# A change to a kernel

A Trainium2 kernel in raw Bass. Each change is traced through the code before it is run; then its result is given, and at the end why.

## The inputs

The reference program's inputs, by name, type and shape:

~~~text
L0_attn_x: float32 [8, 1024, 256]
L0_attn_W_attn: float32 [768, 256]
L0_attn_b_attn: float32 [768]
L0_attn_W_proj: float32 [256, 256]
L0_attn_b_proj: float32 [256]
L0_attn_rel_emb: float32 [32, 16]
L0_ffn_in_proj_w: float32 [768, 256]
L0_ffn_in_proj_b: float32 [768]
L0_ffn_out_proj_w: float32 [256, 256]
L0_ffn_out_proj_b: float32 [256]
L0_ffn_ln1_g: float32 [256]
L0_ffn_ln1_b: float32 [256]
L0_ffn_ln2_g: float32 [256]
L0_ffn_ln2_b: float32 [256]
L0_ffn_wg: float32 [256, 8]
L0_ffn_w1: float32 [8, 256, 1024]
L0_ffn_b1: float32 [8, 1024]
L0_ffn_w2: float32 [8, 1024, 256]
L0_ffn_b2: float32 [8, 256]
~~~

## The kernel

This version passes the check below. Parts that the changes do not touch are left out, as marked.

~~~python
from contextlib import ExitStack
import numpy as np
import concourse.bass as bass
from concourse import mybir
F32 = mybir.dt.float32
BF16 = mybir.dt.bfloat16
I32 = mybir.dt.int32
U32 = mybir.dt.uint32
ALU = mybir.AluOpType
ACT = mybir.ActivationFunctionType
AX = mybir.AxisListType
P = 128
B, T, C = 8, 1024, 256
S = B * T
KB = C // P
TILES = S // P
GT = 4
GW = GT * P
NG = TILES // GT
EPS = 1e-5
FH = 4
# ... lines 22 to 25 left out
AH = 16
AD = C // AH
HG = 4
# ... lines 29 to 32 left out
def bucket_starts():
    half = NBUCKET // 2
    d = np.arange(2 * P)
    far = half + (np.log(np.maximum(d, half).astype(np.float32) / np.float32(half) + np.float32(1e-10))
# ... lines 37 to 39 left out
class Core:
    def __init__(self, nc, ctx):
        self.nc, self.ctx = nc, ctx
        self.ps = ctx.enter_context(nc.psum_tensor("banks", [P, 8, 512], F32))
        self.indirect = [ctx.enter_context(nc.semaphore(f"indirect{i}")) for i in range(8)]
    def keep(self, name, shape, dt=F32):
        return self.ctx.enter_context(self.nc.sbuf_tensor(name, shape, dt))
class Phase(ExitStack):
    def __init__(self, core, name):
        super().__init__()
        self.core, self.name, self.sems = core, name, []
    def sb(self, name, shape, dt=F32):
        return self.enter_context(self.core.nc.sbuf_tensor(f"{self.name}_{name}", shape, dt))
    def sem(self, name):
        sem = self.enter_context(self.core.nc.semaphore(f"{self.name}_{name}"))
        self.sems.append(sem)
        return sem
# ... lines 57 to 59 left out
    def _clear(self):
        for sem in self.sems:
            self.core.nc.gpsimd.sem_clear(sem)
        self.core.nc.all_engine_barrier()
def wait_apart(eng, sem, value):
    eng.wait_ge(sem, value)
# ... lines 66 to 77 left out
def under(g, k):
    return isinstance(g, int) and g < k
def over(ap, count, at):
    return ap.unsqueeze(at).to_broadcast(list(ap.shape[:at]) + [count] + list(ap.shape[at:]))
def prepare_constants(core, d, relrow, neard, neardT):
    nc = core.nc
    core.ident = core.keep("ident", [P, P])
    core.identb = core.keep("identb", [P, P], BF16)
    core.mask = core.keep("mask", [P, 4 * P], BF16)
    core.before = core.keep("before", [P, P])
    core.ones = core.keep("ones", [P, P])
    core.winT = core.keep("winT", [P, KB, 3 * C])
    core.woutT = core.keep("woutT", [P, KB, C])
    core.wattnT = core.keep("wattnT", [P, KB, 3 * C])
    core.wprojT = core.keep("wprojT", [P, KB, C])
    core.wg = core.keep("wg", [P, KB, NE])
    core.rows = {k: core.keep("row_" + k, [P, C]) for k in
                 ("ffn_v", "ffn_out", "ln1_g", "ln1_b", "ln2_g", "ln2_b", "attn_v", "proj")}
    core.ffn_qk_b = core.keep("ffn_qk_b", [P, 4])
    core.attn_qk_b = core.keep("attn_qk_b", [P, 4])
    core.mhalf = core.keep("mhalf", [P, GT])
    starts = bucket_starts()
    order = [(b, s) for b, s in enumerate(starts) if s is not None]
    with Phase(core, "const") as ph:
# ... lines 102 to 108 stand in the diff
        line = ph.sb("line", [AH, 2, 3 * P])
        zero = ph.sb("zero", [AH, P])
        col = ph.sb("col", [P, P], I32)
        coli = ph.sb("coli", [P, P], I32)
# ... lines 113 to 120 stand in the diff
        for m in range(2):
            jobs.append((6 + m, core.woutT, m * P))
        for m in range(6):
            jobs.append((8 + m, core.wattnT, m * P))
        for m in range(2):
            jobs.append((14 + m, core.wprojT, m * P))
        block = ph.block()
        @block.sync
        def _(sp):
            for k, (name, at, n) in enumerate((("L0_ffn_in_proj_w", 0, 6), ("L0_ffn_out_proj_w", 6, 2),
                                               ("L0_attn_W_attn", 8, 6), ("L0_attn_W_proj", 14, 2))):
                sp.dma_start(wraw[:, at:at + n, :], d[name].rearrange("(m p) c -> p m c", p=P)).then_inc(s_w, 16)
# ... lines 133 to 142 left out
            sp.wait_ge(s_linesb, 2)
            sp.dma_start(relrow, line[:, :, :]).then_inc(s_line, 16)
            sp.wait_ge(s_line, 16)
            for way in range(2):
                for h in range(AH):
                    src = bass.AP(tensor=relrow.tensor, offset=(h * 2 + way) * 3 * P, ap=[[1, P], [1, 2 * P]])
# ... lines 149 to 158 stand in the diff
            nc.gpsimd.memset(core.ident[:, :], 0.0).then_inc(s_pool, 1)
            nc.gpsimd.memset(core.ones[:, :], 1.0).then_inc(s_pool, 1)
            pool.wait_ge(s_pool, 2)
            nc.gpsimd.affine_select(out=core.ident[:, :], in_=core.ident[:, :], compare_op=ALU.not_equal, fill=1.0,
                                    base=0, pattern=[[-1, P]], channel_multiplier=1).then_inc(s_ident, 1)
            nc.gpsimd.affine_select(out=core.before[:, :], in_=core.ones[:, :], compare_op=ALU.is_gt, fill=0.0,
                                    base=0, pattern=[[1, P]], channel_multiplier=-1).then_inc(s_pool, 1)
            nc.gpsimd.iota(col[:, :], pattern=[[1, P]], base=P, channel_multiplier=-1).then_inc(s_ident, 1)
            nc.gpsimd.memset(flip[:, :], 0.0).then_inc(s_pool, 1)
            pool.wait_ge(s_pool, 4)
# ... lines 169 to 178 stand in the diff
            def link(ins):
                n[0] += 1
                ins.then_inc(s_dve, 1)
                dve.wait_ge(s_dve, n[0])
            link(nc.vector.memset(zero[:, :], 0.0))
            dve.wait_ge(s_emb, 48)
            link(nc.vector.tensor_scalar(rel[:, :], embT[:, :], -1.0, embT[:, NBUCKET - 1:NBUCKET], ALU.mult, ALU.add))
            for j, (b, lo) in enumerate(order):
                hi = order[j + 1][1] if j + 1 < len(order) else 2 * P
                w, at = hi - lo, 2 * P - hi
                while w:
                    step = min(w, P)
                    nc.vector.tensor_scalar(line[:, 0, at:at + step], zero[:, 0:step], rel[:, b:b + 1], None, ALU.add)
                    at, w = at + step, w - step
                w, at = hi - lo + (hi == 2 * P), P - 1 + lo
                while w:
                    step = min(w, P)
                    nc.vector.tensor_scalar(line[:, 1, at:at + step], zero[:, 0:step], rel[:, b:b + 1], None, ALU.add)
                    at, w = at + step, w - step
            nc.vector.memset(line[:, 1, 0:P - 1], BIG).then_inc(s_linesb, 1)
            nc.vector.memset(line[:, 0, 2 * P:3 * P], BIG).then_inc(s_linesb, 1)
            dve.wait_ge(s_ident, 2)
            link(nc.vector.tensor_copy(core.identb[:, :], core.ident[:, :]))
            link(nc.vector.tensor_scalar(coli[:, :], col[:, :], 15, None, ALU.bitwise_and))
            link(nc.vector.tensor_copy(colf[:, :], coli[:, :]))
            for h in range(FH):
                link(nc.vector.tensor_scalar(core.mask[:, h * P:(h + 1) * P], colf[:, :], 1.0, -BIG, ALU.min, ALU.mult))
# ... lines 206 to 208 left out
            for i, (_, dst, at) in enumerate(jobs):
                dve.wait_ge(s_tps, i + 1)
                nc.vector.tensor_copy(dst[:, :, at:at + P],
                                      core.ps[:, i % 4, 0:KB * P].rearrange("p (k c) -> p k c", k=KB)).then_inc(s_tsb, 1)
            for i in range(len(jobs), len(jobs) + AH):
                dve.wait_ge(s_tps, i + 1)
# ... lines 215 to 234 stand in the diff
            pe.wait_ge(s_w, 64)
            for i, (slot, _, _) in enumerate(jobs):
                if i >= 4:
                    pe.wait_ge(s_tsb, i - 3)
                for k in range(KB):
                    mm = nc.tensor.transpose(core.ps[:, i % 4, k * P:(k + 1) * P], wraw[:, slot, k * P:(k + 1) * P],
                                             core.ident[:, :])
                mm.then_inc(s_tps, 1)
            pe.wait_ge(s_flip, 1)
            pe.wait_ge(s_near, 32 * AH)
            for i in range(len(jobs), len(jobs) + AH):
                pe.wait_ge(s_tsb, i - 3)
                h = 2 * (i - len(jobs))
                nc.tensor.matmul(core.ps[:, i % 4, :], flip[:, :], hankel[:, h:h + 2, :], start=True,
                                 stop=True).then_inc(s_tps, 1)
def prepare_experts(core, d, w12d, b12d):
    nc = core.nc
    FB = FF // P
    with Phase(core, "experts") as ph:
        w12 = ph.sb("w12", [P, KB, NE * C])
        b12 = ph.sb("b12", [P, NE * C])
        s_kept = ph.sem("kept")
# ... lines 257 to 262 left out
        s_w = [ph.sem("w0"), ph.sem("w1")]
        s_b2, s_b1, s_tps, s_tsb, s_w12ps, s_w12sb, s_b1w, s_b12ps, s_b12sb = (
            ph.sem(x) for x in ("b2", "b1", "tps", "tsb", "w12ps", "w12sb", "b1w", "b12ps", "b12sb"))
        block = ph.block()
        @block.sync
        def _(sp):
            sp.dma_start(b2r[:, :], row_bcast(d["L0_ffn_b2"].rearrange("e c -> (e c)"), NE * C)).then_inc(s_b2, 16)
            def body(e, u):
                if not under(e, 2):
                    sp.wait_ge(s_b12ps, e - 1)
                sp.dma_start(w1[:, u, :, :], d["L0_ffn_w1"][bass.ds(e, 1), :, :].rearrange(
                    "o (k p) f -> p (o k) f", p=P)).then_inc(s_w[u], 16)
                sp.dma_start(w2[:, u, :, :], d["L0_ffn_w2"][bass.ds(e, 1), :, :].rearrange(
                    "o (k p) c -> p (o k) c", p=P)).then_inc(s_w[u], 16)
            with nc.allow_non_contiguous_dma("small transposed loads"):
                for e in range(NE):
                    sp.dma_start(b1T[:, e, :], d["L0_ffn_b1"][e, :].rearrange("(k p) -> p k", p=P)).then_inc(s_b1, 16)
            groups(sp, NE, 2, 0, body)
            sp.wait_ge(s_w12sb, NE)
            sp.dma_start(w12d, w12[:, :, :].rearrange("p k c -> p (k c)")).then_inc(s_kept, 16)
            sp.wait_ge(s_b12sb, NE)
            sp.dma_start(b12d, b12[:, :]).then_inc(s_kept, 16)
            sp.wait_ge(s_kept, 32)
        @block.tensor
        def _(pe):
            def body(e, u):
                half = e // 2 if isinstance(e, int) else None
                pe.wait_ge(s_w[u], (e - u) * 16 + 32)
                for q in range(4):
                    if not under(e, 1):
                        pe.wait_ge(s_tsb, e * 4 - 3 + q)
                    for fb in range(2 * q, 2 * q + 2):
                        for k in range(KB):
                            at = (fb % 2 * KB + k) * P
                            mm = nc.tensor.transpose(core.ps[:, q, at:at + P], w1[:, u, k, fb * P:(fb + 1) * P],
                                                     core.ident[:, :])
                    mm.then_inc(s_tps, 1)
                pe.wait_ge(s_tsb, e * 4 + 4)
# ... lines 301 to 315 left out
        def copy_w1T(eng, copy, e, q):
            eng.wait_ge(s_tps, e * 4 + q + 1)
            if not under(e, 1):
                eng.wait_ge(s_w12ps, e)
            copy(w1T[:, 2 * q:2 * q + 2, :], core.ps[:, q, :].rearrange("p (f c) -> p f c", f=2)).then_inc(s_tsb, 1)
        @block.scalar
        def _(act):
            def body(e, u):
                act.wait_ge(s_w12ps, e + 1)
                nc.scalar.copy(w12[:, :, bass.ds(e * C, C)],
                               core.ps[:, 4, :].rearrange("p (k c) -> p k c", k=KB)).then_inc(s_w12sb, 1)
            groups(act, NE, 2, 0, body)
        @block.vector
        def _(dve):
            dve.wait_ge(s_b1, 16 * NE)
            dve.wait_ge(s_b2, 16)
            def body(e, u):
                if not under(e, 1):
                    dve.wait_ge(s_b12ps, e)
                nc.vector.tensor_copy(b1w[:, :, :], b1T[:, bass.ds(e, 1), :].rearrange("p o f -> p (o f)")
                                      .unsqueeze(2).to_broadcast([P, FB, P])).then_inc(s_b1w, 1)
                for q in range(4):
                    copy_w1T(dve, nc.vector.tensor_copy, e, q)
                dve.wait_ge(s_b12ps, e + 1)
                nc.vector.tensor_tensor(b12[:, bass.ds(e * C, C)], core.ps[:, 5, 0:C], b2r[:, bass.ds(e * C, C)],
                                        ALU.add).then_inc(s_b12sb, 1)
            groups(dve, NE, 2, 0, body)
def ffn_attention(core, name, x, y1d, logits):
# ... lines 344 to 346 left out
    with Phase(core, name) as ph:
# ... lines 348 to 354 left out
        probT = ph.sb("probT", [P, FH * P])
# ... lines 356 to 361 left out
        rinv = ph.sb("rinv", [P, 2, FH])
# ... lines 363 to 372 left out
        bank = [core.ps[:, i, :] for i in range(8)]
# ... lines 374 to 376 left out
        block = ph.block()
        @block.sync
        def _(sp):
            def store(n, u):
                sp.wait_ge(s_y1, n + 1)
                sp.dma_start(y1g[:, bass.ds(n * GT * C, GT * C)], y1[:, u, :, :].rearrange(
                    "p t c -> p (t c)")).then_inc(s_store[u], 16)
            def body(n, u):
                if not under(n, 2):
                    sp.wait_ge(s_xres, n - 1)
                    sp.wait_ge(s_xTps, 2 * n - 2)
                sp.dma_start(xin[:, u, :, :].rearrange("p t c -> p (t c)"),
                             xg[:, bass.ds(n * GT * C, GT * C)]).then_inc(s_load[u], 16)
                if not under(n, 3):
                    store(n - 3, 1 - u)
            groups(sp, NG, 4, 0, body)
            for n in range(NG - 3, NG):
                store(n, n % 2)
            for u in range(2):
                sp.wait_ge(s_store[u], 16 * (NG // 2))
        @block.tensor
        def _(pe):
# ... lines 399 to 442 left out
            def scores(n, u, t):
# ... lines 444 to 448 left out
                nc.tensor.matmul(bank[SC[t % 2]], core.identb[:, :], core.mask[:, :], start=True, stop=False,
                                 skip_group_check=True)
                for h in range(FH):
                    mm = nc.tensor.matmul(bank[SC[t % 2]][:, h * P:(h + 1) * P], qT[:, u, h // 2, t * P:(t + 1) * P],
                                          kT[:, u, h, t * P:(t + 1) * P], start=False, stop=(h == FH - 1),
                                          skip_group_check=True)
# ... lines 455 to 555 left out
        def _(act):
            def exps(n, t):
                act.wait_ge(s_negm, 4 * n + t + 1)
                for h in range(FH):
                    ins = nc.scalar.activation(prob[:, t % 2, h, :], bank[SC[t % 2]][:, h * P:(h + 1) * P], ACT.Exp,
                                               bias=negm[:, t % 2, h:h + 1], scale=1.0,
# ... lines 562 to 571 left out
            def k_out(n, u, j):
                act.wait_ge(s_qkps, 4 * n + j + 1)
                for a in range(2):
                    r = slice(a * FD, (a + 1) * FD)
                    ins = nc.scalar.activation(kT[r, u, 2 * (j - 2) + a, :], bank[QK][r, :], ACT.Identity,
                                               bias=core.ffn_qk_b[r, j:j + 1], scale=1.0)
# ... lines 578 to 763 left out
def route(core, name, logits, slot, gate):
    nc = core.nc
    with Phase(core, name) as ph:
# ... lines 767 to 778 left out
        s_dve, s_iota, s_dif, s_ex, s_rt, s_base, s_drt, s_dbase = (ph.sem(x) for x in (
            "dve", "iota", "dif", "ex", "rt", "base", "drt", "dbase"))
        bank = [core.ps[:, i, :] for i in range(8)]
        block = ph.block()
        @block.gpsimd
        def _(pool):
            nc.gpsimd.iota(ei[:, :], pattern=[[1, NE]], base=0, channel_multiplier=0).then_inc(s_iota, 1)
        @block.scalar
        def _(act):
            act.wait_ge(s_dif, 1)
            nc.scalar.activation(ex[:, :, :], dif[:, :, :], ACT.Exp).then_inc(s_ex, 1)
        @block.tensor
        def _(pe):
            pe.wait_ge(s_rt, 1)
            nc.tensor.matmul(bank[0][:, 0:NE], core.before[:, :], rowtot[:, 0:NE], start=True, stop=True)
            nc.tensor.matmul(bank[1][:, 0:NE], core.ones[:, :], rowtot[:, 0:NE], start=True, stop=True).then_inc(s_base, 1)
            pe.wait_ge(s_drt, 1)
            nc.tensor.matmul(bank[2][:, 0:1], core.before[:, :], rowtot[:, NE:NE + 1], start=True, stop=True).then_inc(s_dbase, 1)
# ... lines 797 to 864 left out
        block = ph.block()
        @block.sync
        def _(sp):
            for n in range(NG):
                if n >= RING:
                    sp.wait_ge(s_sent[n % RING], base + 16 * GT * (n // RING))
                sp.dma_start(ring[:, n % RING, :, :].rearrange("p t c -> p (t c)"),
                             y1g[:, n * GT * C:(n + 1) * GT * C]).then_inc(s_load[n % RING], 16)
        @block.gpsimd
        def _(pool):
            for n in range(NG):
                pool.wait_ge(s_load[n % RING], 16 * (n // RING + 1))
                for t in range(GT):
                    i = n * GT + t
                    pool.indirect_dma_start(disp, bass.IndirectOffsetOnAxis(ap=slot[:, i:i + 1], axis=0),
                                            ring[:, n % RING, t, :], None).then_inc(s_sent[n % RING], 16)
            for r in range(RING):
                pool.wait_ge(s_sent[r], base + 16 * TILES // RING)
def experts(core, name, disp, zd, w12d, b12d):
    nc = core.nc
    with Phase(core, name) as ph:
# ... lines 886 to 893 left out
        s_tps, s_tsb0, s_tsb1, s_zps, s_zsb = (ph.sem(x) for x in ("tps", "tsb0", "tsb1", "zps", "zsb"))
        bank = [core.ps[:, i, :] for i in range(8)]
        rows = disp.rearrange("(g p t) c -> g p (t c)", p=P, t=GT)
        outs = zd.rearrange("(g p t) c -> g p (t c)", p=P, t=GT)
        block = ph.block()
        @block.sync
        def _(sp):
            def body(n, u):
                if not under(n, 2):
                    sp.wait_ge(s_tps, 2 * (n - 1))
                if under(n, 1):
                    sp.dma_start(w12[:, :, :].rearrange("p k c -> p (k c)"), w12d).then_inc(s_w, 16)
                    sp.dma_start(b12[:, :], b12d).then_inc(s_w, 16)
                sp.dma_start(xs[:, u, :, :].rearrange("p t c -> p (t c)"), rows[bass.ds(n, 1), :, :].rearrange(
                    "o p c -> p (o c)")).then_inc(s_load[u], 16)
            groups(sp, NG, 2, 0, body)
# ... lines 910 to 942 left out
        def _(act):
            def xT_out(n, u):
                act.wait_ge(s_tps, 2 * n + 1)
                nc.scalar.copy(xT[:, u, 0, :], bank[2 * u]).then_inc(s_tsb0, 1)
            xT_out(0, 0)
            def body(n, u):
                if not (isinstance(n, int) and n == NG - 1):
                    xT_out(n + 1, 1 - u)
                act.wait_ge(s_zsb, 2 * n + 2)
                act.dma_start(outs[bass.ds(n, 1), :, :].rearrange("o p c -> p (o c)"),
                              z[:, u, :, :].rearrange("p t c -> p (t c)")).then_inc(s_store[u], 16)
            groups(act, NG, 2, 2, body)
            for u in range(2):
                act.wait_ge(s_store[u], 16 * (NG // 2))
# ... lines 957 to 975 left out
def combine(core, name, x, y1d, zd, out, slot, gate, base):
# ... lines 977 to 979 left out
    with Phase(core, name) as ph:
# ... lines 981 to 985 left out
        mv, ve, rs, nb = (ph.sb(n, s) for n, s in (("mv", [P, 2, GT, 2]), ("ve", [P, 2, GT]),
# ... lines 987 to 993 left out
        block = ph.block()
# ... lines 995 to 1041 left out
        def _(act):
            def root(n, r):
                act.wait_ge(s_ve, n + 1)
                nc.scalar.activation(ve[:, r % 2, :], ve[:, r % 2, :], ACT.Sqrt).then_inc(s_sd, 1)
            root(0, 0)
            def body(n, r):
                if not (isinstance(n, int) and n == NG - 1):
                    root(n + 1, r + 1)
                act.wait_ge(s_rs, n + 1)
                for t in range(GT):
                    ins = nc.scalar.activation(res[:, r, t, :], res[:, r, t, :], ACT.Identity,
                                               bias=nb[:, r % 2, t:t + 1], scale=rs[:, r % 2, t:t + 1])
                ins.then_inc(s_norm, 1)
            quads(act, body)
# ... lines 1056 to 1106 left out
def attention_qkv(core, x, qd, kd, vall):
    nc = core.nc
    rows = x.rearrange("(g t p) c -> g p t c", p=P, t=GT)
    with Phase(core, "qkv") as ph:
# ... lines 1111 to 1113 left out
        part = ph.sb("part", [P, 4, 3, GW], BF16)
# ... lines 1115 to 1117 left out
        (s_xst, s_xmv, s_xve, s_xrs, s_xn, s_tps, s_tsb0, s_tsb1, s_qkps, s_f, s_hi, s_r, s_mid, s_lo, s_vps, s_vsb) = (
            ph.sem(x) for x in ("xst", "xmv", "xve", "xrs", "xn", "tps", "tsb0", "tsb1", "qkps", "f", "hi", "r",
                                "mid", "lo", "vps", "vsb"))
        bank = [core.ps[:, i, :] for i in range(8)]
# ... lines 1122 to 1124 left out
        block = ph.block()
# ... lines 1126 to 1180 left out
        def _(act):
# ... lines 1182 to 1184 left out
            def high(n, j):
# ... lines 1186 to 1188 left out
                nc.scalar.copy(part[:, j, 0, :], f[:, j, :]).then_inc(s_hi, 1)
            def middle(n, j):
                act.wait_ge(s_r, 4 * n + j + 1)
                nc.scalar.copy(part[:, j, 1, :], f[:, j, :]).then_inc(s_mid, 1)
# ... lines 1193 to 1206 left out
        def _(dve):
            def x_stats(n, u):
# ... lines 1209 to 1217 left out
                nc.vector.tensor_scalar(xve[:, :], xmv[:, :, 1], EPS, None, ALU.add).then_inc(s_xve, 1)
# ... lines 1219 to 1224 left out
            def value(n, j):
# ... lines 1226 to 1228 left out
                nc.vector.tensor_scalar(f[:, j, :], bank[QK[j]], core.attn_qk_b[:, j:j + 1],
                                        -(AD ** -0.5) if j < 2 else 1.0, ALU.add, ALU.mult).then_inc(s_f, 1)
            def rest(n, j):
                dve.wait_ge(s_hi, 4 * n + j + 1)
                nc.vector.tensor_tensor(f[:, j, :], f[:, j, :], part[:, j, 0, :], ALU.subtract).then_inc(s_r, 1)
            def xT_out(n, u):
                dve.wait_ge(s_tps, 2 * n + 2)
                nc.vector.tensor_copy(xT[:, u, 1, :], bank[1]).then_inc(s_tsb1, 1)
            def v_out(n, u, h):
                dve.wait_ge(s_vps, 2 * n + h + 1)
                j = u * GT + 2 * h
                nc.vector.tensor_tensor(
# ... lines 1241 to 1243 left out
                    ALU.add).then_inc(s_vsb, 1)
# ... lines 1245 to 1268 left out
        def _(pool):
            def x_rstd(n):
                pool.wait_ge(s_xve, n + 1)
                nc.gpsimd.tensor_tensor(xrs[:, :], xve[:, :], core.mhalf[:, :], ALU.pow).then_inc(s_xrs, 1)
            x_rstd(0)
            x_rstd(1)
            def body(n, u):
                for j in range(4):
                    pool.wait_ge(s_mid, 4 * n + j + 1)
                    nc.gpsimd.tensor_tensor(part[:, j, 2, :], f[:, j, :], part[:, j, 1, :], ALU.subtract).then_inc(s_lo, 1)
                if exist(n)[1]:
                    x_rstd(n + 2)
            groups(pool, NG, 2, 2, body)
# ... lines 1282 to 1284 left out
def triples(eng, count, lo, hi, body):
    for g in range(lo):
        body(g, g % 3)
    with eng.Fori(lo // 3, (count - hi) // 3) as it:
        for u in range(3):
            body(it * 3 + u, u)
    for g in range(count - hi, count):
        body(g, g % 3)
# ... lines 1293 to 1302 stand in the diff
    HALF = QB // 2
    HW = HALF * P
    K6 = len(Q_PARTS) * AD
    KROWS = K6 + LOW_PARTS
    STEPS = QB * HG
    GROUPS = key_major_tiles()
    NGR = len(GROUPS)
    TILES_OF = [len(g) for g in GROUPS]
    FIRST = [sum(TILES_OF[:g]) for g in range(NGR + 1)]
# ... lines 1312 to 1325 stand in the diff
    whole = sum(map(slot_cost, range(NT))) / sum(map(step_cost, range(STEPS)))
    ends = [sum(slot_cost(q) for q in range(t + 1)) for t in range(NT)]
    slot_of = [next((t for t in range(NT) if ends[t] > whole * sum(step_cost(q) for q in range(s)) - 1e-9), NT - 1)
               for s in range(STEPS)]
    STEPS_AT = [[s for s in range(STEPS) if slot_of[s] == t] for t in range(NT)]
    LOW_AT = [slot_of[STEPS // 2 - 1], NT - 1]
    PV_AT = {FIRST[g + 1] + 1: g for g in range(NGR - 1)}
    COPY_AT = [FIRST[HALF1 + 1] - 1, FIRST[1] - 1]
    TURN_AT = [FIRST[HALF1 + 1] + 2, FIRST[1] + 2]
    FIN_AT = [TURN_AT[0] + 2, TURN_AT[1] + 2]
    with Phase(core, "attn") as ph:
# ... lines 1337 to 1343 stand in the diff
        low = ph.sb("low", [P, 2, 32])
        lowT = ph.sb("lowT", [P, 2, 32])
        lowr = ph.sb("lowr", [P, 2, 32])
        lowp = ph.sb("lowp", [P, 2, 3, 32], BF16)
        rinv = ph.sb("rinv", [P, 2, HALF, HG])
        s_load = [ph.sem(f"load{i}") for i in range(3)]
        s_bT = [ph.sem(f"bT{i}") for i in range(3)]
        s_near = [ph.sem(f"near{hh}") for hh in range(HG)]
        s_part = [ph.sem("part0"), ph.sem("part1")]
# ... lines 1353 to 1361 stand in the diff
        obank = [core.ps[:, 6, :], core.ps[:, 7, :]]
        def after(n, u):
            return n + 1, (u + 1) % 3
        def before(n, u):
            return n - 1, (u + 2) % 3
        def last(n):
            return isinstance(n, int) and n == NU - 1
        block = ph.block()
        @block.sync
        def _(sp):
            def load(n, u):
                if not under(n, 3):
                    sp.wait_ge(s_ST, NT * (n - 2))
                for r, a in enumerate(Q_PARTS):
                    for half in range(2):
                        sp.dma_start(qst[r * AD:(r + 1) * AD, u, half, :, :],
                                     qd[bass.ds(n * HG * AD, HG * AD), a, half * HW:(half + 1) * HW].rearrange(
                                         "(h d) t -> d h t", d=AD)).then_inc(s_load[u], 16)
                for r, a in enumerate(K_PARTS):
                    sp.dma_start(kst[r * AD:(r + 1) * AD, u, :, :],
# ... lines 1382 to 1388 stand in the diff
                for hh in range(HG):
                    if not under(n, 1):
                        sp.wait_ge(s_low, STEPS * (n - 1) + STEPS // 2 + (hh + 1) * HALF)
                    sp.dma_start(bias[:, hh, T - 2 * P:T], neard[bass.ds(n % NHG * HG + hh, 1), :, :].rearrange(
                        "h p k -> p (h k)")).then_inc(s_near[hh], 16)
            def rows(n, u, half):
                sp.wait_ge(s_part[half], n + 1)
                for quad in range(4):
                    sp.dma_start(lowd[bass.ds(n * 2 + half, 1), :, :].rearrange(
                        "o s (c q r) -> o q c s r", q=4, r=32)[:, quad, :, :, :].rearrange("o c s r -> (o c) s r"),
                        lowp[quad * 32:quad * 32 + HALF * HG, half, :, :]).then_inc(s_lowd[half], 16)
                sp.wait_ge(s_lowd[half], 64 * n + 64)
                sp.dma_start(qst[K6:KROWS, u, half, :, :].rearrange("s h t -> s (h t)"),
# ... lines 1402 to 1404 left out
            near(0)
# ... lines 1406 to 1409 left out
            def body(n, u):
# ... lines 1411 to 1414 left out
                if not (isinstance(n, int) and n + 2 >= NU):
                    near(n + 2)
                if not last(n):
                    rows(*after(n, u), 1)
            triples(sp, NU, 3, 2, body)
        @block.tensor
        def _(pe):
            def scores(n, u, s):
                half, hh, ii = step(s)
                if s == 0:
                    pe.wait_ge(s_load[u], (n - u) * (LOADS // 3) + LOADS)
                if not (under(n, 1) and s < 2):
                    pe.wait_ge(s_low, STEPS * n + s - 1)
                w = (half * HALF + ii + 1) * P
                for a in range(0, w, 512):
                    e = min(w, a + 512)
                    mm = nc.tensor.matmul(score[s % 2][:, a:e], qst[0:K6, u, half, hh, ii * P:(ii + 1) * P],
# ... lines 1432 to 1459 stand in the diff
                pe.wait_ge(s_exp, NT * n + FIRST[g + 1])
                half = GROUPS[g][0][0]
                if g == 0:
                    pe.wait_ge(s_vb, n + 1)
                if g in (0, HALF1) and not under(n, 1):
                    pe.wait_ge(s_fin[half], n)
# ... lines 1466 to 1479 stand in the diff
                for ii in range(HALF):
# ... lines 1481 to 1486 stand in the diff
            def body(n, u):
                for t in range(NT):
                    tile(n, u, t)
                    if not last(n):
                        for s in STEPS_AT[t]:
                            scores(*after(n, u), s)
# ... lines 1493 to 1496 left out
                    if t == TURN_AT[0]:
                        turn_back(n, 0)
                    if t == TURN_AT[1] and not under(n, 1):
                        turn_back(n - 1, 1)
            triples(pe, NU, 3, 2, body)
            weigh_v(NU - 1, (NU - 1) % 3, NGR - 1)
# ... lines 1503 to 1516 stand in the diff
                    act.wait_ge(s_Y, 2 * n + half)
                nc.scalar.copy(oT[:, :], obank[half]).then_inc(s_Osb, 1)
            def body(n, u):
                for t in range(NT):
                    exps(n, u, t)
                    if t == COPY_AT[0]:
# ... lines 1523 to 1528 stand in the diff
        def _(dve):
            def minimum(n, s):
                half, hh, ii = step(s)
                i = half * HALF + ii
                if s < HALF * HG and ii == 0:
                    dve.wait_ge(s_near[hh], 16 * n + 16)
                wait_apart(dve, s_S, STEPS * n + s + 1)
                w = (i + 1) * P
                part = score[s % 2][:, 0:w]
                c = hh * HALF + ii
                nc.vector.tensor_tensor_reduce(out=part, in0=part, in1=bias[:, hh, T - w:T], scale=1.0,
                                               scalar=BIG, op0=ALU.add, op1=ALU.min,
                                               accum_out=low[:, half, c:c + 1]).then_inc(s_low, 1)
            def turn_low(n, half):
                dve.wait_ge(s_low, STEPS * n + STEPS // 2 * (half + 1))
                if not under(n, 1):
                    dve.wait_ge(s_part[half], n)
                nc.vector.transpose(lowT[:, half, :], low[:, half, :]).then_inc(s_lowT, 1)
            def finish(n, half):
                dve.wait_ge(s_Y, 2 * n + half + 1)
                turned = obank[half].rearrange("p (i h d) -> p i h d", i=HALF, h=HG)
                nc.vector.reciprocal(rinv[:, half, :, :], turned[:, :, :, AD]).then_inc(s_rinv, 1)
                dve.wait_ge(s_rinv, 2 * n + half + 1)
                nc.vector.tensor_tensor(
# ... lines 1553 to 1555 left out
                    over(rinv[:, half, :, :].rearrange("p i h -> p (i h)"), AD, 2), ALU.mult).then_inc(s_fin[half], 1)
            nc.vector.memset(bias[:, :, 0:T - 2 * P], 0.0).then_inc(s_bz, 1)
            nc.vector.memset(low[:, :, :], 0.0).then_inc(s_lz, 1)
            dve.wait_ge(s_bz, 1)
            dve.wait_ge(s_lz, 1)
# ... lines 1561 to 1580 left out
        def _(pool):
            def values(n, u):
                if not under(n, 3):
                    pool.wait_ge(s_PV, NGR * (n - 2))
                nc.gpsimd.tensor_copy(vb[:, u, :, :, 0:AD], vall[:, bass.ds(n, 1), :, :].rearrange(
                    "p o j (h d) -> p (o j) h d", h=HG)).then_inc(s_vb, 1)
            def parts(n, half):
                count = 6 * n + 3 * half
                wait_apart(pool, s_lowT, 2 * n + half + 1)
                if not under(n, 1):
                    wait_apart(pool, s_lowd[half], 64 * n)
                nc.gpsimd.tensor_copy(lowp[:, half, 0, :], lowT[:, half, :]).then_inc(s_chain, 1)
                wait_apart(pool, s_chain, count + 1)
                nc.gpsimd.tensor_tensor(lowr[:, half, :], lowT[:, half, :], lowp[:, half, 0, :],
                                        ALU.subtract).then_inc(s_chain, 1)
                wait_apart(pool, s_chain, count + 2)
                nc.gpsimd.tensor_copy(lowp[:, half, 1, :], lowr[:, half, :]).then_inc(s_chain, 1)
                wait_apart(pool, s_chain, count + 3)
                nc.gpsimd.tensor_tensor(lowp[:, half, 2, :], lowr[:, half, :], lowp[:, half, 1, :],
                                        ALU.subtract).then_inc(s_part[half], 1)
            nc.gpsimd.memset(vb[:, :, :, :, :], 0.0).then_inc(s_vz, 1)
            pool.wait_ge(s_vz, 1)
            nc.gpsimd.memset(vb[:, :, :, :, AD:AD + 1], 1.0).then_inc(s_vz, 1)
            pool.wait_ge(s_vz, 2)
            nc.gpsimd.memset(kst[K6:KROWS, :, :, :], -1.0).then_inc(s_one, 1)
            pool.wait_ge(s_one, 1)
# ... lines 1607 to 1615 left out
def attention_out(core, x, vall, out):
    nc = core.nc
    rows, outs = (a.rearrange("(g t p) c -> g p t c", p=P, t=GT) for a in (x, out))
    with Phase(core, "proj") as ph:
# ... lines 1620 to 1622 left out
        s_load = [ph.sem("load0"), ph.sem("load1")]
        s_store = [ph.sem("store0"), ph.sem("store1")]
        s_y, s_xb, s_tps, s_tsb0, s_tsb1, s_ops, s_osb = (ph.sem(x) for x in (
            "y", "xb", "tps", "tsb0", "tsb1", "ops", "osb"))
        bank = [core.ps[:, i, :] for i in range(8)]
        block = ph.block()
        @block.sync
        def _(sp):
            def body(n, u):
                if not under(n, 2):
                    sp.wait_ge(s_store[u], (n - u) * 8)
                sp.dma_start(xr[:, u, :, :], rows[bass.ds(n, 1), :, :, :].rearrange(
                    "o p t c -> p (o t) c")).then_inc(s_load[u], 16)
            groups(sp, NG, 2, 0, body)
        @block.gpsimd
        def _(pool):
            def body(n, u):
                if not under(n, 2):
                    pool.wait_ge(s_tps, 2 * (n - 1))
                nc.gpsimd.tensor_copy(y[:, u, :, :].rearrange("p t (g d) -> p t g d", g=NHG),
                                      vall[:, bass.ds((n - u) * 2, NHG), u * GT:(u + 1) * GT, :].rearrange(
                                          "p g t d -> p t g d")).then_inc(s_y, 1)
            groups(pool, NG, 2, 0, body)
        @block.tensor
        def _(pe):
            def transposes(n, u):
# ... lines 1649 to 1652 left out
                for k in range(KB):
# ... lines 1654 to 1656 left out
                    mm.then_inc(s_tps, 1)
# ... lines 1658 to 1674 left out
        def _(act):
            def yT_out(n, u):
                act.wait_ge(s_tps, 2 * n + 1)
                nc.scalar.copy(yT[:, u, 0, :], bank[2 * u]).then_inc(s_tsb0, 1)
            yT_out(0, 0)
            def body(n, u):
                if not (isinstance(n, int) and n == NG - 1):
                    yT_out(n + 1, 1 - u)
                act.wait_ge(s_osb, 2 * n + 2)
                act.dma_start(outs[bass.ds(n, 1), :, :, :].rearrange("o p t c -> p (o t) c"),
                              xr[:, u, :, :]).then_inc(s_store[u], 16)
            groups(act, NG, 2, 2, body)
            for u in range(2):
                act.wait_ge(s_store[u], 16 * (NG // 2))
        @block.vector
        def _(dve):
            def yT_out(n, u):
                dve.wait_ge(s_tps, 2 * n + 2)
                nc.vector.tensor_copy(yT[:, u, 1, :], bank[2 * u + 1]).then_inc(s_tsb1, 1)
            yT_out(0, 0)
            def body(n, u):
# ... lines 1696 to 1698 left out
                nc.vector.tensor_tensor(xr[:, u, :, :], xr[:, u, :, :], over(core.rows["proj"][:, :], GT, 1),
                                        ALU.add).then_inc(s_xb, 1)
                dve.wait_ge(s_xb, n + 1)
                for h in range(2):
                    dve.wait_ge(s_ops, 2 * n + h + 1)
                    nc.vector.tensor_tensor(xr[:, u, 2 * h:2 * h + 2, :],
                                            bank[4 + h].rearrange("p (t c) -> p t c", t=2),
                                            xr[:, u, 2 * h:2 * h + 2, :], ALU.add).then_inc(s_osb, 1)
# ... lines 1707 to 1717 left out
def macaron(nc, d, out):
    def scratch(name, shape, dt=F32):
        return nc.dram_tensor(name, shape, dt, kind="Internal").ap()
    x = d["L0_attn_x"].rearrange("b t c -> (b t) c")
    y = out.rearrange("b t c -> (b t) c")
    x1, x2, y1d, disp, zd = (scratch(n, (S, C)) for n in ("x1", "x2", "y1d", "disp", "zd"))
    w12d, b12d = scratch("w12d", (P, KB * NE * C)), scratch("b12d", (P, NE * C))
# ... lines 1725 to 1731 stand in the diff
        prepare_constants(core, d, relrow, neard, neardT)
        prepare_experts(core, d, w12d, b12d)
        ffn(core, "ffn1", x, y1d, disp, zd, w12d, b12d, x1, 0)
        with Phase(core, "attention") as ph:
            vall = ph.sb("vall", [P, B * NHG, QB, HG * AD])
            attention_qkv(core, x1, qd, kd, vall)
            attention_core(core, qd, kd, neard, neardT, lowd, vall)
# ... lines 1739 to 1761 left out
~~~

## The check

Each version is built for the chip and then run in the instruction-level simulator with its race detector on. The run must end, and the outputs must be finite and agree with the reference within bounds. A version can fail by a data race, a semaphore race, a deadlock, NaN or inf, wrong values, a read of memory that it has not written, or a refusal by the build. The simulator fills memory that was never written with NaN and refuses most reads of bytes that still belong to an earlier tile.

## Change 1, to the kernel above

~~~diff
--- before.py
+++ after.py
@@ -102,7 +102,6 @@
         wraw = ph.sb("wraw", [P, 16, C])
         hankel = ph.sb("hankel", [P, 2 * AH, 2 * P])
         toeplitz = ph.sb("toeplitz", [P, 2 * AH, 2 * P])
-        split = ph.sb("split", [P, AH, 3, 2 * P], BF16)
         flip = ph.sb("flip", [P, P])
         embT = ph.sb("embT", [AH, NBUCKET])
         rel = ph.sb("rel", [AH, NBUCKET])
@@ -113,8 +112,8 @@
         colf = ph.sb("colf", [P, P])
         s_w, s_emb, s_rows, s_line, s_near, s_neard, s_flip = (
             ph.sem(x) for x in ("w", "emb", "rows", "line", "near", "neard", "flip"))
-        s_pool, s_dve, s_ident, s_tps, s_tsb, s_linesb, s_hi, s_rest, s_mid, s_split = (
-            ph.sem(x) for x in ("pool", "dve", "ident", "tps", "tsb", "linesb", "hi", "rest", "mid", "split"))
+        s_pool, s_dve, s_ident, s_tps, s_tsb, s_linesb = (
+            ph.sem(x) for x in ("pool", "dve", "ident", "tps", "tsb", "linesb"))
         jobs = []
         for m in range(6):
             jobs.append((m, core.winT, m * P))
@@ -149,10 +148,11 @@
                     sp.dma_start(hankel[:, way * AH + h, :], src).then_inc(s_near, 16)
             sp.wait_ge(s_tsb, len(jobs) + AH // 2)
             sp.dma_start(neard.rearrange("h p k -> p h k"), toeplitz[:, 0:AH, :]).then_inc(s_neard, 16)
-            sp.wait_ge(s_split, AH // 2)
-            sp.dma_start(neardT.rearrange("h p k -> p h k"), split[:, :, :, :].rearrange("p h a c -> p h (a c)")
-                         ).then_inc(s_neard, 16)
-            sp.wait_ge(s_neard, 32)
+            sp.wait_ge(s_tsb, len(jobs) + AH)
+            for at, w in ((0, 2 * P), (2 * P, P)):
+                sp.dma_start(neardT[:, :, at:at + w].rearrange("h p k -> p h k"), toeplitz[:, AH:2 * AH, 0:w]
+                             ).then_inc(s_neard, 16)
+            sp.wait_ge(s_neard, 48)
             sp.wait_ge(s_rows, 16 * 9)
         @block.gpsimd
         def _(pool):
@@ -169,10 +169,6 @@
             nc.gpsimd.affine_select(out=flip[:, :], in_=flip[:, :], compare_op=ALU.not_equal, fill=1.0,
                                     base=1 - P, pattern=[[1, P]], channel_multiplier=1).then_inc(s_flip, 1)
             nc.gpsimd.memset(core.mhalf[:, :], -0.5).then_inc(s_pool, 1)
-            for i in range(AH // 2):
-                pool.wait_ge(s_mid, i + 1)
-                nc.gpsimd.tensor_tensor(split[:, 2 * i:2 * i + 2, 2, :], toeplitz[:, AH + 2 * i:AH + 2 * i + 2, :],
-                                        split[:, 2 * i:2 * i + 2, 1, :], ALU.subtract).then_inc(s_split, 1)
         @block.vector
         def _(dve):
             n = [0]
@@ -215,20 +211,6 @@
                 h = 2 * (i - len(jobs))
                 nc.vector.tensor_copy(toeplitz[:, h:h + 2, :], core.ps[:, i % 4, :].rearrange(
                     "p (h k) -> p h k", h=2)).then_inc(s_tsb, 1)
-            for i in range(AH // 2):
-                dve.wait_ge(s_hi, i + 1)
-                far = toeplitz[:, AH + 2 * i:AH + 2 * i + 2, :]
-                nc.vector.tensor_tensor(far, far, split[:, 2 * i:2 * i + 2, 0, :], ALU.subtract).then_inc(s_rest, 1)
-        @block.scalar
-        def _(act):
-            for i in range(AH // 2):
-                act.wait_ge(s_tsb, len(jobs) + AH // 2 + i + 1)
-                nc.scalar.copy(split[:, 2 * i:2 * i + 2, 0, :], toeplitz[:, AH + 2 * i:AH + 2 * i + 2, :]
-                               ).then_inc(s_hi, 1)
-            for i in range(AH // 2):
-                act.wait_ge(s_rest, i + 1)
-                nc.scalar.copy(split[:, 2 * i:2 * i + 2, 1, :], toeplitz[:, AH + 2 * i:AH + 2 * i + 2, :]
-                               ).then_inc(s_mid, 1)
         @block.tensor
         def _(pe):
             pe.wait_ge(s_ident, 1)
@@ -1293,10 +1275,21 @@
 def key_major_tiles():
     half = QB // 2
     heads, pairs = [(h,) for h in range(HG)], [(h, h + 1) for h in range(0, HG, 2)]
-    shapes = ([(0, [(0, 0, 4)], heads), (0, [(1, 1, 3), (3, 3, 1)], heads), (0, [(2, 2, 2)], pairs)]
-              + [(1, [(j, half, 4)], heads) for j in range(half + 1)]
-              + [(1, [(5, 5, 3), (7, 7, 1)], heads), (1, [(6, 6, 2)], pairs)])
-    return [[(a, [(h, *p) for h in hs for p in pieces]) for hs in of] for a, pieces, of in shapes]
+    far = [(1, False, [(j, half, 4)], heads) for j in range(3)]
+    shapes = [(0, True, [(0, 0, 2), (1, 1, 2)], heads),
+              (0, False, [(0, 2, 2), (1, 3, 1)], None),
+              (0, True, [(2, 2, 2), (3, 3, 1)], heads),
+              far[0],
+              (1, True, [(4, 4, 2), (5, 5, 2)], heads),
+              far[1],
+              (1, True, [(6, 6, 2), (7, 7, 1), (3, 4, 1)], heads),
+              far[2],
+              (1, False, [(3, 5, 3), (5, 7, 1)], heads),
+              (1, False, [(4, 6, 2)], pairs)]
+    a, b = shapes[1][2]
+    thirds = [[(0, *a), (0, *b), (1, *b)], [(1, *a), (2, *a)], [(2, *b), (3, *a), (3, *b)]]
+    return [[(part, near, [(h, *p) for h in hs for p in pieces]) for hs in of] if of else
+            [(part, near, third) for third in thirds] for part, near, pieces, of in shapes]
 def attention_core(core, qd, kd, neard, neardT, lowd, vall):
     nc = core.nc
     NU = B * NHG
@@ -1312,14 +1305,11 @@
     NT = FIRST[-1]
     TILE = [(g, i, *GROUPS[g][i]) for g in range(NGR) for i in range(TILES_OF[g])]
     HALF1 = next(g for g in range(NGR) if GROUPS[g][0][0] == 1)
+    SEEDED = [sum(1 for q in TILE[:t] if q[3]) for t in range(NT + 1)]
     def step(s):
         return s // (HALF * HG), s // HALF % HG, s % HALF
-    def near_of(j, qb, nb):
-        if qb == j:
-            return 0, min(nb, 2)
-        return (1, 1) if qb == j + 1 else (0, 0)
     def slot_cost(t):
-        return 0.45 + 0.16 * sum(near_of(j, qb, nb)[1] for _, j, qb, nb in TILE[t][3])
+        return 1.1 if TILE[t][3] else 0.6
     def step_cost(s):
         half, _, ii = step(s)
         return 0.29 + 0.133 * (half * HALF + ii + 1)
@@ -1337,7 +1327,7 @@
         qst = ph.sb("qst", [KROWS, 3, 2, HG, HW], BF16)
         kst = ph.sb("kst", [KROWS, 3, HG, T], BF16)
         bias = ph.sb("bias", [P, HG, T])
-        biasT = ph.sb("biasT", [P, 3, HG, 3, 2 * P], BF16)
+        biasT = ph.sb("biasT", [P, 3, HG, 3 * P])
         vb = ph.sb("vb", [P, 3, QB, HG, 32])
         probT = ph.sb("probT", [P, 2, HG, 512])
         oT = ph.sb("oT", [P, HW])
@@ -1353,9 +1343,10 @@
         s_lowd = [ph.sem("lowd0"), ph.sem("lowd1")]
         s_row = [ph.sem("row0"), ph.sem("row1")]
         s_fin = [ph.sem("fin0"), ph.sem("fin1")]
-        (s_vz, s_one, s_vb, s_bz, s_lz, s_S, s_low, s_lowT, s_chain, s_ST, s_exp, s_PV, s_Osb, s_Y, s_rinv) = (
+        (s_vz, s_one, s_vb, s_bz, s_lz, s_S, s_low, s_lowT, s_chain, s_ST, s_exp, s_PV, s_Osb, s_Y, s_rinv,
+         s_marked, s_seed) = (
             ph.sem(x) for x in ("vz", "one", "vb", "bz", "lz", "S", "low", "lowT", "chain", "ST", "exp", "PV", "Osb",
-                                "Y", "rinv"))
+                                "Y", "rinv", "marked", "seed"))
         LOADS = 16 * 3 * len(Q_PARTS)
         score = [core.ps[:, 0:2, :].rearrange("p a b -> p (a b)"), core.ps[:, 2:4, :].rearrange("p a b -> p (a b)")]
         tbank = [core.ps[:, 4, :], core.ps[:, 5, :]]
@@ -1382,7 +1373,7 @@
                                  kd[bass.ds(n * HG * AD, HG * AD), a, :].rearrange("(h d) t -> d h t", d=AD)
                                  ).then_inc(s_load[u], 16)
                 for hh in range(HG):
-                    sp.dma_start(biasT[:, u, hh, :, :].rearrange("p a c -> p (a c)"),
+                    sp.dma_start(biasT[:, u, hh, :],
                                  neardT[bass.ds(n % NHG * HG + hh, 1), :, :].rearrange("h p k -> p (h k)")
                                  ).then_inc(s_bT[u], 16)
             def near(n):
@@ -1432,28 +1423,21 @@
                                           kst[0:K6, u, hh, a:e], start=True, stop=True)
                 mm.then_inc(s_S, 1)
             def tile(n, u, t):
-                _, _, half, pieces = TILE[t]
+                _, _, half, near, pieces = TILE[t]
                 if t == 0:
-                    pe.wait_ge(s_bT[u], (n - u) * 64 // 3 + 64 if isinstance(n, int) else (n - u) // 3 * 64 + 64)
                     pe.wait_ge(s_row[0], 16 * n + 16)
                 if t == FIRST[HALF1]:
                     pe.wait_ge(s_row[1], 16 * n + 16)
-                if not (under(n, 1) and t < 2):
+                if near:
+                    pe.wait_ge(s_seed, SEEDED[NT] * n + SEEDED[t + 1])
+                elif not (under(n, 1) and t < 2):
                     pe.wait_ge(s_exp, NT * n + t - 1)
                 at = 0
                 for k, (hh, j, qb, nb) in enumerate(pieces):
                     x = (qb - half * HALF) * P
                     mm = nc.tensor.matmul(tbank[t % 2][:, at:at + nb * P], kst[:, u, hh, j * P:(j + 1) * P],
-                                          qst[:, u, half, hh, x:x + nb * P], start=(k == 0), stop=False,
+                                          qst[:, u, half, hh, x:x + nb * P], start=(k == 0 and not near), stop=False,
                                           skip_group_check=True)
-                    at += nb * P
-                at = 0
-                for hh, j, qb, nb in pieces:
-                    c, cb = near_of(j, qb, nb)
-                    for part in range(3 if cb else 0):
-                        mm = nc.tensor.matmul(tbank[t % 2][:, at:at + cb * P], core.identb[:, :],
-                                              biasT[:, u, hh, part, c * P:(c + cb) * P], start=False, stop=False,
-                                              skip_group_check=True)
                     at += nb * P
                 mm.then_inc(s_ST, 1)
             def weigh_v(n, u, g):
@@ -1466,14 +1450,16 @@
                 pieces = []
                 for i in range(TILES_OF[g]):
                     at = 0
-                    for hh, j, qb, nb in GROUPS[g][i][1]:
+                    for hh, j, qb, nb in GROUPS[g][i][2]:
                         pieces.append((j, hh, qb, nb, i, at))
                         at += nb * P
+                begun = set(range(HG)) if g not in (0, HALF1) else set()
                 for j, hh, qb, nb, i, at in sorted(pieces):
                     x = (qb - half * HALF) * P
                     mm = nc.tensor.matmul(obank[half][32 * hh:32 * hh + 32, x:x + nb * P], vb[:, u, j, hh, :],
-                                          probT[:, g % 2, i, at:at + nb * P], start=(j == 0),
+                                          probT[:, g % 2, i, at:at + nb * P], start=hh not in begun,
                                           stop=(g in (HALF1 - 1, NGR - 1)), skip_group_check=True)
+                    begun.add(hh)
                 mm.then_inc(s_PV, 1)
             def turn_back(n, half):
                 pe.wait_ge(s_Osb, 2 * n + half + 1)
@@ -1481,6 +1467,8 @@
                     mm = nc.tensor.transpose(obank[half][:, ii * P:(ii + 1) * P], oT[:, ii * P:(ii + 1) * P],
                                              core.ident[:, :])
                 mm.then_inc(s_Y, 1)
+            for i in range(2):
+                nc.tensor.matmul(tbank[i], core.identb[:, :], core.mask[:, :], start=True, stop=True).then_inc(s_marked, 1)
             pe.wait_ge(s_one, 1)
             for s in range(STEPS):
                 scores(0, 0, s)
@@ -1503,14 +1491,31 @@
             turn_back(NU - 1, 1)
         @block.scalar
         def _(act):
+            def seed(n, u, t):
+                pieces = TILE[t][4]
+                if t == 0:
+                    act.wait_ge(s_bT[u], (n - u) * 64 // 3 + 64 if isinstance(n, int) else (n - u) // 3 * 64 + 64)
+                if not (under(n, 1) and t < 2):
+                    act.wait_ge(s_exp, NT * n + t - 1)
+                w = sum(nb for *_, nb in pieces) * P
+                near = biasT[:, u, pieces[0][0], :]
+                if w == 4 * P:
+                    nc.scalar.copy(tbank[t % 2].rearrange("p (a c) -> p a c", a=2), over(near[:, 0:2 * P], 2, 1)).then_inc(s_seed, 1)
+                else:
+                    nc.scalar.copy(tbank[t % 2][:, 0:w], near).then_inc(s_seed, 1)
             def exps(n, u, t):
-                g, i, _, pieces = TILE[t]
-                w = sum(nb for _, _, _, nb in pieces) * P
+                g, i, _, _, pieces = TILE[t]
                 act.wait_ge(s_ST, NT * n + t + 1)
                 if i == 0 and not (under(n, 1) and g < 2):
                     act.wait_ge(s_PV, NGR * n + g - 1)
+                w = sum(nb for *_, nb in pieces) * P
                 nc.scalar.activation(probT[:, g % 2, i, 0:w], tbank[t % 2][:, 0:w], ACT.Exp, scale=-1.0
                                      ).then_inc(s_exp, 1)
+                if t + 2 < NT:
+                    if TILE[t + 2][3]:
+                        seed(n, u, t + 2)
+                elif TILE[t + 2 - NT][3] and not last(n):
+                    seed(*after(n, u), t + 2 - NT)
             def copy_o(n, half):
                 act.wait_ge(s_PV, NGR * n + (HALF1, NGR)[half])
                 if not (under(n, 1) and half == 0):
@@ -1523,6 +1528,9 @@
                         copy_o(n, 0)
                     if t == COPY_AT[1] and not under(n, 1):
                         copy_o(n - 1, 1)
+            act.wait_ge(s_marked, 2)
+            seed(0, 0, 0)
+            seed(0, 0, 1)
             triples(act, NU, 3, 2, body)
             copy_o(NU - 1, 1)
         @block.vector
@@ -1725,7 +1733,7 @@
     qd, kd = (scratch(n, (B * C, 3, T), BF16) for n in ("qparts", "kparts"))
     relrow = scratch("relrow", (AH, 2, 3 * P))
     neard = scratch("neard", (AH, P, 2 * P))
-    neardT = scratch("neardT", (AH, P, 3 * 2 * P), BF16)
+    neardT = scratch("neardT", (AH, P, 3 * P))
     lowd = scratch("lowd", (2 * B * NHG, LOW_PARTS, HG * T // 2), BF16)
     with ExitStack() as ctx:
         core = Core(nc, ctx)
~~~

### Trace

1. The diff, hunk by hunk.
   - Const phase: buffer `split` and semaphores `s_hi`, `s_rest`, `s_mid`, `s_split` go. `neardT` is stored in two fp32 DMAs from `toeplitz`, and the final `s_neard` wait is 48. The pool, vector and scalar split loops are removed.
   - `key_major_tiles`: new shapes with a near flag and the `thirds` tiles.
   - Tables: `SEEDED` is added, `near_of` is dropped, and `TILE` rows have five fields.
   - `biasT` becomes fp32 `[P,3,HG,3*P]`. Semaphores `s_marked` and `s_seed` are new.
   - PE: `tile` waits on `s_seed` for near tiles and omits `start` there, and the bias matmuls go. `weigh_v` uses `begun`. Two marker matmuls write banks 4 and 5.
   - ACT: `seed` writes `tbank`, and is called from `exps` and before the loop.
   - DRAM `neardT` becomes `(AH, P, 3*P)` fp32.

2. Const stores. `sp.wait_ge(s_tsb, len(jobs) + AH)` means 16+16 = 32 vector copies. The `toeplitz` copies number 16, two heads each, so all 32 planes are written. The DMAs fill columns 0:256 and 256:384. With the one for `neard` that makes three increments of 16, and 48 matches. Nothing writes `toeplitz` afterwards, because the vector subtraction that did is gone. Both sides of each DMA are fp32 with a contiguous last dim.

3. Space. Old `biasT` took 3\*4\*3\*256\*2 = 18432 bytes and the new one takes 3\*4\*384\*4 = 18432 bytes. `split` is freed. No growth.

4. Do the shapes cover the causal triangle? Half 0: j=0 has qb 0,1 then 2,3; j=1 has 1,2 then 3; j=2 has 2,3; j=3 has 3. Half 1: j=0..2 have 4..7; j=3 has 4 then 5..7; j=4 has 4,5 then 6,7; j=5 has 5,6 then 7; j=6 has 6,7; j=7 has 7. Each pair occurs once. The thirds hold a and b for each of the four heads, 4P wide each.

5. Are the seeds the right bias? A 4P seed is diagonal, next, diagonal, next. For `(6,6,2),(7,7,1),(3,4,1)` that gives 6-6, 6-7, 7-7 and 3-4, all matching. The 3P seed reads `near` as diagonal, next, diagonal, for `(2,2,2),(3,3,1)`. Shapes agree at 384 columns, and at `[P,2,256]` for the broadcast form. ScalarE may write 4-byte PSUM data.

6. Does a seed survive `start=False`? The Trainium skill's PSUM page says a ScalarE write leaves the written bits alone and a matmul without `first_mm` adds where the bit is set. The marker matmul has 512 columns and 128 output partitions, so it sets all bits of banks 4 and 5. A far tile clears them with its first piece, but every far shape is 4P wide (thirds, `(j,4,4)`, 3+1, and pairs of 2), so its pieces set all 512 columns again. A near tile clears nothing. `act.wait_ge(s_marked, 2)` orders the first seeds after the markers. That closes.

7. `weigh_v` bits. Group 0 starts once per head quadrant, at j=0. Then `(1,1,2)` adds on column block 1 and overwrites block 2, whose bit was cleared. Group 1 adds at 2 and overwrites 3. Half 1 begins with `(0,4,4)`, full width. `begun` is preset for the other groups. Correct.

8. Tile counts. `TILES_OF` is 4,3,4,4,4,4,4,4,4,2, so `FIRST` is 0,4,7,11,15,19,23,27,31,35,37 and `HALF1` is 3. NT = 37. The old list gave 4+4+2 + 20 + 4+2 = 36. Near tiles are 16 per unit. For t=0 the PE waits for `s_seed` 1, for t=1 for 2. For t=7, `SEEDED[8]` = 5, and ACT issues that seed after exp 5. The counts match the issue order.

9. Middle trip, bank reuse. `seed(n,u,7)` waits `s_exp` >= 37n+6, so exp 5 is complete. It read bank 5 (t odd), the bank tile 7 uses. The PE then waits on that seed. Within a unit, t and t+2 share a bank and the order holds. Far tile 36 waits `s_exp` >= 37n+35, meaning exp 34 is done, also the same bank.

10. Does the bank parity hold at the unit's end? `tbank[t % 2]` with NT = 37: tile 35 uses `tbank[1]`, tile 36 uses `tbank[0]`, and tile 0 of the next unit uses `tbank[0]` as well. After `exps(n,u,35)`, t+2 = 37 is not below NT, so the branch `TILE[t + 2 - NT][3]` takes tile 0, which is near, and calls `seed(*after(n, u), 0)`. With n=0 that is seed(1,1,0). Its waits are `s_bT[1]` and `s_exp` >= 37\*1+0-1 = 36, which exps 0..35 satisfy. It then writes all 512 columns of `tbank[0]`, bank 4.

11. What touches bank 4 at that point? The PE's tile 36 of unit 0 is far, and may start once `s_exp` >= 35. Its matmuls write all of bank 4 with `start` on the first piece. ACT's last `s_ST` wait before the seed is in `exps(0,0,35)`, value 36, which covers tiles 0..35 only. The wait for 37, covering tile 36, comes in `exps(0,0,36)`, after the seed in ACT's queue. The PE does not wait for seed(1,1,0) before tile 36 either; its `s_seed` wait for 17 stands before unit 1's tile 0. Nothing orders the two writes to bank 4.

12. Could another wait order them indirectly? `exps` at t=35 has i == 0 and waits `s_PV` >= 10n+8, which is group 7's weighing. `PV_AT` places it at `FIRST[8]+1` = 32, before tile 36 on the PE. The `s_bT` wait concerns DMA only. `copy_o` stands at t=14 and 3. No printed wait connects seed and tile 36. The skill's PSUM page adds that two engines on one bank and quadrant at the same time collide. If the seed lands after the matmuls, exp 36 reads bias in place of scores; that wrong value follows the race.

13. Remaining places. For seed(n+1,1), the tile is 1 in bank 5, last read by exp 35, with `s_exp` >= 37(n+1) required, so it is ordered. `biasT` reload for unit n waits `s_ST` >= 37(n-2), which follows unit n-3's seeds through the PE's waits. `probT` group reuse is held by `s_PV`; group 1 with three tiles still has its weigher at t=8, before group 3's exp at 11. No wait cycle appears: tile 36 needs exp 34 only, and seed(1,1,0) needs nothing from tile 36.

14. Weighing. Steps 2 to 9 close. The odd NT in steps 10 and 11 leaves ACT's seed and PE's tile 36 unordered on bank 4 at every unit boundary from unit 0 on, on every schedule. The forecast is a data race in PSUM; wrong values would be its consequence and no hang is expected.

Verdict before the run: it fails with a data race (chance of passing: 4 in 100).

### Result

The version failed with a data race.

~~~text
PsumBankConflict: PSUM bank conflict (core 0): Activation WRITE(banks) and the earlier PE WRITE(banks) both use PSUM bank 4, partitions 0-31, and nothing orders them: the earlier instruction is PE instruction #2837 and engine Activation is only synchronized with PE instructions through #2835.
Prior Instruction I-6912 :  PE Matmult out=[dt.float32@banks_set+2304:[[4096, 128], [1, 256]]] in=[dt.bfloat16@attn_qst_set+3840:[[12288, 99], [1, 256]], dt.bfloat16@attn_kst_set+3584:[[12288, 99], [1, 128]]] start_tensor_calc=False stop_tensor_calc=False tile_size=(128, 128) tile_position=(0, 0)  update:S[attn_ST]++1
Current Instruction I-9419 : ACT TensorCopy wait:S[attn_exp]>=36 out=[dt.float32@banks_set+2048:[[4096, 128], [1, 512]]] in=[dt.float32@attn_biasT_set+1536:[[4608, 128], [0, 2], [1, 256]]]  update:S[attn_seed]++1
~~~

## Trying a fix

Steps 10 and 11 found it. PE #2837 is tile 36's second piece (offset 2304, head 3, j=4, qb=6), whose start is 2048; the ACT copy waiting for `attn_exp` 36 is seed(1,1,0). With odd NT that seed must follow exp 36.

~~~diff
--- before.py
+++ after.py
@@ -1497,5 +1497,5 @@
                     act.wait_ge(s_bT[u], (n - u) * 64 // 3 + 64 if isinstance(n, int) else (n - u) // 3 * 64 + 64)
                 if not (under(n, 1) and t < 2):
-                    act.wait_ge(s_exp, NT * n + t - 1)
+                    act.wait_ge(s_exp, NT * n + max(t - 1, 0))
                 w = sum(nb for *_, nb in pieces) * P
                 near = biasT[:, u, pieces[0][0], :]
@@ -1515,6 +1515,7 @@
                     if TILE[t + 2][3]:
                         seed(n, u, t + 2)
-                elif TILE[t + 2 - NT][3] and not last(n):
-                    seed(*after(n, u), t + 2 - NT)
+                elif t == NT - 1 and not last(n):
+                    seed(*after(n, u), 0)
+                    seed(*after(n, u), 1)
             def copy_o(n, half):
                 act.wait_ge(s_PV, NGR * n + (HALF1, NGR)[half])
~~~

Seed 0 now stands behind exp 36's `s_ST` wait and waits for `s_exp` 37n, so tile 36's writes and its read of bank 4 are over. Seed 1 keeps its place, and the seed order and counts stay. Tile 36 needs only exp 34, so no cycle arises. The cost is less overlap at unit boundaries. The remaining risk is a second fault in the new shapes or written bits that the first race hid. Chance of passing: 88 in 100.

The patched version passed the check.

The pass confirms that holding the next unit's first seed behind exp 36 orders both uses of bank 4. It cures the fault and keeps the seeding, the markers and the new tiles; the patched version was not run on a chip. In the try, the words "whose start is 2048" fit bank 4 and tile 36's first piece; the second piece starts at 2304. It gives up seeding tile 0 while tile 36 runs. An even total from `key_major_tiles` is another place.

## Why change 1 failed

A wait two tiles back covers the last user of a bank only while the bank index alternates across the whole sequence of tiles. `tbank[t % 2]` restarts with each unit, so the rule needs an even NT or a boundary wait for all of the previous unit's exps. Before the change NT was 36, and PE alone wrote scores and bias, in its own queue order and behind its `s_exp` wait.

A chip would be harmed: the Trainium skill's PSUM page makes simultaneous access by two engines to one bank and quadrant an error, and the code lets the seed overwrite live scores.

The trace in hindsight. Steps 10 and 11 decided it, and the message confirms the bank, the wait value and the unit boundary. Step 12 correctly found that the `s_PV` wait does not cover tile 36. The wrong values of step 12 were not shown, since the checker stopped at the bank conflict. The patched version leaves the seeding on set written bits (step 6) and the `begun` logic (step 7) as the change wrote them, and its pass agrees with both steps, though neither was tested alone.

To carry over. When a tile list changes under a two-bank rotation indexed by `t % 2` that restarts each unit, recount the tiles: with an odd total, the write for the next unit's first tile, issued two tiles ahead, hits the bank of the last tile, and its wait covers one tile too few.
